# A change to a kernel

A Trainium2 kernel in Tile. Each change is traced through the code before it is run; then its result is given, and at the end why.

## The inputs

From the reference program:

~~~python
kernel_name = 'mk_prb_d2_jaxref_r4_b881b1'
~~~

The reference program's inputs, by name, type and shape:

~~~text
L0_attn_x: float32 [2, 2048, 256]
L0_attn_W_in: float32 [768, 256]
L0_attn_W_out: float32 [256, 256]
L0_attn_W_g1: float32 [128, 256]
L0_attn_W_g2: float32 [256, 128]
L0_attn_ln_w: float32 [256]
L0_ffn_weight: float32 [256, 256]
L0_ffn_bias: float32 [256]
L1_attn_Wq: float32 [256, 256]
L1_attn_bq: float32 [256]
L1_attn_Wk: float32 [256, 256]
L1_attn_bk: float32 [256]
L1_attn_Wv: float32 [256, 256]
L1_attn_bv: float32 [256]
L1_attn_Wf: float32 [256, 256]
L1_attn_bf: float32 [256]
L1_ffn_gate_W: float32 [8, 256]
L1_ffn_W_gate: float32 [8, 1024, 256]
L1_ffn_W_up: float32 [8, 1024, 256]
L1_ffn_W_down: float32 [8, 256, 1024]
~~~

## The kernel

This version passes the check below. Parts that the changes do not touch are left out, as marked.

~~~python
import math
from collections import deque
from contextlib import ExitStack
from functools import partial
from types import SimpleNamespace
import numpy as np
import concourse.bass as bass
import concourse.tile as tile
from concourse import bass_isa, mybir
from concourse._compat import with_exitstack
F32 = mybir.dt.float32
BF16 = mybir.dt.bfloat16
# ... lines 13 to 17 left out
P = 128
B, N, E = 2, 2048, 256
NT = B * N // P
TPB = N // P
ST = 512
NSTRIP = B * N // ST
HG = 2
# ... lines 25 to 29 left out
QT = 256
# ... lines 31 to 39 left out
NFULL = (2 * B * N + NE * (BS // 2 - 1)) // BS
# ... lines 41 to 67 left out
class LayerNorm:
# ... lines 69 to 74 left out
    def see(self, src, first, begin=lambda ins: ins):
# ... lines 76 to 79 left out
        for i in range(n):
            self.nc.vector.bn_aggr(self.mv[:, first + i, :], st[:, i, :])
    def apply(self, dst, src, eps=LN_EPS):
# ... lines 83 to 87 left out
        for i in range(4):
            nc.vector.tensor_scalar(
                dst[:, i, :], src[:, i, :], mv[:, i, 0:1], rstd[:, i : i + 1],
                ALU.subtract, ALU.mult,
# ... lines 92 to 113 left out
def mx_steps(nc, pool, src, v, scales, pin=lambda ins: ins, begin=lambda ins: ins):
# ... lines 115 to 133 left out
    nc.vector.scalar_tensor_tensor(nr, pw, 1.5 * 2.0**20, r, ALU.mult, ALU.subtract)
# ... lines 135 to 299 left out
class Projections:
# ... lines 301 to 330 left out
    def queries_keys(self, s, xT, pool, psum, mm):
# ... lines 332 to 334 left out
        for j in range(2):
            for g in range(2):
# ... lines 337 to 350 left out
                squares.append(square)
        return squares
    def greatest(self, s, squares, psum, mm):
        ps = psum.tile([P, ST], F32, tag="mm", name="norm_ps")
# ... lines 355 to 378 left out
def layer0(ctx, tc, a, acc, spans, c, operands, projections, besides):
# ... lines 380 to 385 left out
    ps_s = ctx.enter_context(tc.tile_pool(name="l0ps_s", bufs=2, space=PSUM))
    def mm(*args, **kwargs):
        tc.keep_in_program_order(nc.tensor.matmul(*args, **kwargs))
# ... lines 389 to 410 left out
    sums = load("sums", early(2, P), a["sums"], nc.scalar)
# ... lines 412 to 454 left out
    class Strip:
        def __init__(self, s):
# ... lines 457 to 459 left out
            self.first = s % (NSTRIP // B) == 0
            self.last = (s + 1) % (NSTRIP // B) == 0
# ... lines 462 to 499 left out
        def quantise(self, begin=lambda ins: ins):
# ... lines 501 to 503 left out
            for i in range(2):
                v = p1.tile([P, 2 * E], F32, tag="mx_v", name="mx_v", bufs=2)
                self.xd.append(v.rearrange("p (c e) -> p c e", e=E))
# ... lines 507 to 512 left out
        def queries_begin(self):
            self.q = p2.tile([P, HG, ST], F32, tag="q", name="q")
            found = []
            for h in range(HG):
# ... lines 517 to 526 left out
                found.append((ps, ls))
            self.found = []
            for h, (ps, ls) in enumerate(found):
                cs = ps_m.tile([P, 4, P], F32, tag="mm", name="c_ps")
                for n in range(4):
                    mm(
                        cs[:, n, :], lhsT=self.soft[:, n, h * P : (h + 1) * P], rhs=sums[:, 0, :],
# ... lines 534 to 539 left out
                self.found.append((ps, ls, cs))
        def queries_end(self):
            for h, (ps, ls, cs) in enumerate(self.found):
                arg = p2.tile([P, 4, P], F32, tag="arg", name="arg")
                tc.keep_in_program_order(nc.vector.tensor_tensor(arg, cs, ls, ALU.subtract))
# ... lines 545 to 552 left out
        def keys(self):
            self.kt = p2.tile([P, 4, E], F32, tag="kt", name="kt", bufs=1)
            for n2 in range(2):
                ps = ps_m.tile([P, 2, E], F32, tag="mm", name="k_ps")
                for n in range(2):
                    mm(
                        ps[:, n, :], lhsT=sums[:, 1, :], rhs=self.soft[:, 2 * n2 + n, :],
# ... lines 560 to 562 left out
                nc.vector.tensor_tensor(
                    part, ps, self.logit[:, 2 * n2 : 2 * n2 + 2, :], ALU.subtract
# ... lines 565 to 630 left out
        def keep(self, n):
            nonlocal kept
            if not (self.last and n == 3):
# ... lines 634 to 636 left out
        def chunk(self, n):
            nonlocal state, kept
            both = ps_s.tile([P, 2, HG, P], F32, tag="sm", name="o_ds_ps")
            o_ps, ds_ps = both[:, 0, :, :], both[:, 1, :, :]
            none = self.first and n == 0
            final = self.last and n == 3
# ... lines 643 to 685 left out
        def sum_up(self):
            self.norm = LayerNorm(nc, p2, expo, "2")
            for n2 in range(2):
                ps = ps_m.tile([P, 2, E], F32, tag="mm", name="y_ps")
# ... lines 690 to 740 left out
        after = strips[s + 1] if s + 1 < NSTRIP else None
        later = strips[s + 2] if s + 2 < NSTRIP else None
        before = strips[s - 1] if s else None
# ... lines 744 to 809 left out
def general_layer0(ctx, tc, a, acc, xn2T, la, c):
# ... lines 811 to 817 left out
    ps_s = ctx.enter_context(tc.tile_pool(name="l0ps_s", bufs=2, space=PSUM))
# ... lines 819 to 847 left out
        ps = ps_m.tile([P, 2, P], F32, tag="mm", name="wtr")
# ... lines 849 to 854 left out
    for s in range(NSTRIP):
# ... lines 856 to 893 left out
        ps = ps_m.tile([P, ST], F32, tag="mm", name="g1_ps")
# ... lines 895 to 991 left out
        for c2 in range(2):
            ps = ps_m.tile([P, 2, E], F32, tag="mm", name="y_ps")
# ... lines 994 to 1023 left out
class Sinkhorn:
    def __init__(self, nc, pool, psum, la, ones_mat):
        self.nc, self.pool, self.psum, self.la, self.ones_mat = nc, pool, psum, la, ones_mat
# ... lines 1027 to 1032 left out
    def take(self, t, axis):
        t = t.unsqueeze(axis).to_broadcast([P, NT, NE])
        self.nc.vector.tensor_tensor(self.la, self.la, t, ALU.subtract)
    def rows(self):
# ... lines 1037 to 1039 left out
        first = self.done == 0
        if first:
# ... lines 1042 to 1050 left out
        if first:
# ... lines 1052 to 1071 left out
def general_attention(ctx, tc, a, acc, xn2T, la, c, routing):
# ... lines 1073 to 1077 left out
    ps_o = ctx.enter_context(tc.tile_pool(name="l1ps_o", bufs=2, space=PSUM))
# ... lines 1079 to 1099 left out
    for i in range(2):
        t = w.tile([P, 4, HR], F32, tag=f"nmax{i}", name=f"nmax{i}")
        nc.vector.memset(t, 0.0)
        nmax.append(t)
# ... lines 1104 to 1142 left out
    def maxima(g, qt, qa, ka):
        forward = g < NG // 2
        for qs in range(4):
# ... lines 1146 to 1176 left out
            pending.append((qa, q0, nm))
    def attend(g, qt, qa, ka, va):
# ... lines 1179 to 1189 left out
        for n, kb in enumerate(kbs):
# ... lines 1191 to 1213 left out
            late.append((n, kb, c0, c1, pt))
# ... lines 1215 to 1226 left out
    def project_out(b, g, qt, o_sb):
        for q2 in range(2):
            ps = ps_m.tile([P, 2, E], F32, tag="mm", name="y_ps")
# ... lines 1230 to 1272 left out
def by_columns(multiply, out, left, *args, **how):
    for r in range(0, left.shape[1], HR):
        multiply(out[r : r + HR], left[:, r : r + HR], *args, **how)
class DirectSinkhorn:
    def __init__(self, nc, vector, pool, psum, la, pi, grown, ones_mat):
        self.nc, self.vector = nc, vector
        self.pool, self.psum, self.ones_mat = pool, psum, ones_mat
        self.la, self.pi, self.grown = la, pi, grown
    def steps(self):
# ... lines 1282 to 1285 left out
        vector.tensor_tensor(
            self.la, self.la, rmax.unsqueeze(2).to_broadcast(full), ALU.subtract
# ... lines 1288 to 1329 left out
def _units():
    tiles = QT // P
    def pieces_of(way, group, r, qt):
# ... lines 1333 to 1335 left out
        for j in range(1, tiles * (N // QT - 1 - qt if way else qt) + 1):
            width = min(QT, reach - 1 - P * (j - 1))
            if width > 0:
                width = -(-width // 32) * 32
                kb = qt * tiles + tiles - 1 + j if way else qt * tiles - j
                found.append((kb, QT - width if way else 0, width, None))
# ... lines 1342 to 1345 left out
    for r in range(4):
        row = deque()
        for n, ((b, way, qt), group, bank) in enumerate(parts):
            row.append((n, deque(pieces_of(way, group, r, qt))))
        rows.append(row)
    units = []
    done, begun = [[None] * len(parts) for _ in range(4)], set()
    while any(rows):
        this = len(units)
        left, masks = [deque() for _ in range(4)], []
        for r, row in enumerate(rows):
            at = slots = 0
            while row and at < WIDE:
# ... lines 1359 to 1362 left out
                first = (r, n) not in begun
# ... lines 1364 to 1386 left out
                left[r].append((r, *parts[n], kb, q0, q0 + now, at, first, not found))
                if diagonal is not None:
                    m0, m1 = max(diagonal, 0), min(diagonal + P, now)
                    if m0 < m1:
                        masks.append((r, parts[n][0][1], at + m0, m1 - m0, m0 - diagonal))
# ... lines 1392 to 1394 left out
        while any(left):
# ... lines 1396 to 1398 left out
            pieces.append(piece)
        ended = [part for n, part in enumerate(parts)
                 if all(d[n] is not None for d in done) and max(d[n] for d in done) == this]
        units.append((pieces, widths, masks, ended))
# ... lines 1403 to 1406 left out
):
# ... lines 1408 to 1410 left out
    ps_o = ctx.enter_context(tc.tile_pool(name="aps_o", bufs=1, space=PSUM))
# ... lines 1412 to 1424 left out
        ps = ps_m.tile([P, E], F32, tag="mm", name="b_ps")
# ... lines 1426 to 1435 left out
    def decide():
# ... lines 1437 to 1461 left out
        ps = ps_m.tile([1, P + 1], F32, tag="mm", name="d_ps")
# ... lines 1463 to 1469 left out
        both = p2.tile([1, P // 2], F32, tag="dboth", name="dboth")
        vector.tensor_tensor(both, row[:, 0 : P // 2], row[:, P // 2 : P], ALU.mult)
        vector.tensor_scalar(both, both, 0.98 * LIMIT**2, None, ALU.is_le)
        ok = p2.tile([1, 1], F32, tag="dok", name="dok")
        vector.tensor_reduce(ok, both, AX.X, ALU.min)
# ... lines 1475 to 1494 left out
        ps = ps_m.tile([P, 2, E], F32, tag="mm", name="f_ps")
# ... lines 1496 to 1503 left out
    def scores(pieces, widths):
        pt = p2.tile([P, 4, WIDE], F32, tag="pt", name="pt", bufs=4)
        scs = [ps_m.tile([P, WIDE], F32, tag="mm", name="sc") if width else None for width in widths]
        for r, (b, way, qt), group, bank, kb, q0, q1, at, first, last in pieces:
# ... lines 1508 to 1524 left out
    def weighted_sums(pieces, pt):
        for r, (b, way, qt), group, bank, kb, q0, q1, at, first, last in pieces:
            h, to = group * 4 + r, (1 - group) * QT
            nc.tensor.matmul(
                sums[bank][r * HR : (r + 1) * HR, to + q0 : to + q1],
                lhsT=values[b, way][:, kb, h * VC : h * VC + HR], rhs=pt[:, r, at : at + q1 - q0],
                start=first, stop=last,
            )
    units = _units()
    sums = [ps_o.tile([P, 2 * QT], F32, tag=f"o{n}", name="o_ps") for n in range(2)]
# ... lines 1535 to 1538 left out
    def add_up():
        pieces, pt, ended = waiting.popleft()
        weighted_sums(pieces, pt)
        for step, group, bank in ended:
# ... lines 1543 to 1545 left out
            vector.transpose(
                copies[step][:, group].rearrange("p j c -> p (j c)"), sums[bank][:, part]
            )
            if group:
                if len(chores) > 1:
                    do_chore()
                chores.append(normalise(*step, copies.pop(step)))
# ... lines 1553 to 1567 left out
    def rooms(name, n, shape, dt=F32):
# ... lines 1569 to 1590 left out
        rest = partial(large, "pt", 3)
        by_tile = partial(lambda t: t.rearrange("p (i r) -> p i r", r=P))
        if name == "xT":
            return by_tile(rest()[:, 3 * ST :] if n % 2 else early[:, 0:ST])
        if name == "xt":
            room = early[:, (2 + n % 2) * 2 * P : (3 + n % 2) * 2 * P]
            if n % 4 > 1:
                room = (routing.first, routing.second)[n % 2].rearrange("p t e -> p (t e)")
# ... lines 1599 to 1613 left out
        if name.endswith("_ps"):
            pool, tag = (ps_o, f"o{n % 2}") if name == "y_ps" else (ps_m, "mm")
# ... lines 1616 to 1619 left out
    ahead = experts.todo[0:2]
    for n, (pieces, widths, masks, ended) in enumerate(units):
# ... lines 1622 to 1643 left out
        before = len(chores)
        waiting.append((pieces, pt, ended))
# ... lines 1646 to 1667 left out
class Routing:
    def __init__(self, tc, vector, pool, a, c, group):
# ... lines 1670 to 1680 left out
        self.tri, self.pidx, self.bidx, self.eidx, self.before, self.rows = (
            self.constants.values()
        )
        self.weights = self.rows[:, :, 0:NE]
        self.first, self.second = (
            pool.tile([P, NT, NE], F32, tag=name, name=name) for name in ("first", "second")
# ... lines 1687 to 1694 left out
    def steps(self, pool, psum, pi):
        nc, vector = self.nc, self.vector
        first, second = self.first, self.second
# ... lines 1698 to 1720 left out
        part = tile_("sk_part", [P, NT, NE], tag="sk_part")
        for r, mark, to in ((0, first, self.weights), (1, second, part)):
# ... lines 1723 to 1728 left out
        both = tile_("both", [P, NT, NE], tag="sk_rank")
        vector.tensor_tensor(both, first, second, ALU.add)
        yield
        flat = both.rearrange("p t e -> p (t e)")
# ... lines 1733 to 1738 left out
        vector.tensor_tensor(
            place.rearrange("p t e -> p (t e)"), in_front[:, 0, :],
            upto.rearrange("p t e -> p (t e)"), ALU.subtract,
# ... lines 1742 to 1777 left out
        vector.tensor_tensor(start, end[:, 0, :], full, ALU.subtract)
        vector.tensor_scalar(start, start, float(BS), None, ALU.mult)
        away = tile_("away", [P, NE])
        vector.tensor_tensor(away, end[:, 1, :], small, ALU.subtract)
# ... lines 1782 to 1799 left out
        for to, mark in zip(self.places, (first, second)):
# ... lines 1801 to 1864 left out
    def sends(self):
        gpsimd = InOrder(self.tc, self.nc.gpsimd)
        for t in range(NT):
            for to in self.places:
# ... lines 1869 to 1873 left out
                self.c.sent.append(send.name)
# ... lines 1875 to 1880 left out
                self.tc.add_manual_dep(
# ... lines 1882 to 1885 left out
                    reason="the first waits for the table's rows to be laid",
                )
                yield
class Block:
    def __init__(self, e, n, b):
        self.e, self.n, self.b = e, n, b
        self.tiles, self.rows, self.first = NC, BS, b * BS
# ... lines 1893 to 1907 left out
    def load_places(self):
        self.at = self.e.rooms("at", self.n, [P, NC, RW])
        load = self.e.nc.sync.dma_start(
            out=self.at,
            in_=self.e.c.table[self.first : self.first + self.rows, :].rearrange(
# ... lines 1913 to 1921 left out
        nc, rooms, keep = self.e.nc, self.e.rooms, self.e.tc.keep_in_program_order
        self.to = rooms("to", self.n, [P, NC], I32)
# ... lines 1924 to 1934 left out
    def combine(self, u, part=range(4)):
# ... lines 1936 to 1938 left out
        s1, s2, s4 = (e.rooms("combo", 3 * u + n, [P, ST]) for n in range(3))
        sums = (
            (s1, up[0], up[1], ALU.add), (up[0], gate[0], up[0], ALU.subtract),
            (s2, s1, gate[0], ALU.subtract), (s4, gate[1], s2, ALU.subtract),
        )
        for n in part:
            e.vector.tensor_tensor(*sums[n])
        self.factors[u] = (gate[0], gate[1], s4, up[1], s1, s2, up[0])
    def open_rows(self):
        e, vector = self.e, self.e.vector
        ps = e.rooms("x_ps", self.n, [P, 2 * BS]).rearrange("p (i r) -> p i r", r=P)
# ... lines 1950 to 1954 left out
        vector.tensor_tensor(t, x[:, 1:3, :], x[:, 0:2, :], ALU.subtract)
        vector.tensor_tensor(s[:, 0, :], x[:, 2, :], t[:, 0, :], ALU.subtract)
        vector.tensor_tensor(s[:, 1, :], x[:, 3, :], s[:, 0, :], ALU.subtract)
        x11, x22, x21 = x[:, 0, :], x[:, 2, :], x[:, 3, :]
        self.turned = (x11, x21, x22, s[:, 1, :], t[:, 0, :], s[:, 0, :], t[:, 1, :])
    def hidden(self, others, meanwhile):
        e = self.e
        self.hT = e.rooms("hT", self.n, [P, NFC, BS])
        for u in range(2):
# ... lines 1964 to 1966 left out
            def product(n, ps, first=False, last=False):
                for f in range(4):
                    e.tensor.matmul(
                        ps[:, f, :], lhsT=self.factors[u][n - 1][:, f * P : (f + 1) * P],
                        rhs=self.turned[n - 1], start=first and f == 0, stop=last and f == 3, skip_group_check=True,
                    )
            sg = e.rooms("sg", u, [P, 2, 4, P])
            one, two = (self.hT[:, 4 * u : 4 * u + 4, c * P : (c + 1) * P] for c in range(2))
            product(1, w, first=True)
            e.scalar.copy(sg[:, 0], w)
            product(2, z, first=True, last=True)
# ... lines 1978 to 1980 left out
            product(6, w)
            e.scalar.copy(sg[:, 1], w)
            e.scalar.activation(sg[:, 0], sg[:, 0], AF.Silu)
            product(5, v, first=True)
            next(others, None)
            product(7, w)
# ... lines 1987 to 1991 left out
            product(4, w, last=True)
            e.vector.tensor_tensor(one, sg[:, 0], w, ALU.mult)
            product(3, v, last=True)
# ... lines 1995 to 1998 left out
    def add_rows(self, apart=False):
        y = self.e.rooms("y", self.n, [P, NC, E])
        if apart:
            parts = [self.e.rooms("y_ps", self.n + c, [P, ST])[:, 0:E] for c in range(NC)]
        else:
            ps = self.e.rooms("y_ps", self.n, [P, NC * E]).rearrange("p (c d) -> p c d", c=NC)
# ... lines 2005 to 2010 left out
                    )
                    if n < NFC - 2 or c < NC - 1 and not apart:
                        yield
                if apart and half:
                    self.send(c, parts[c], y, f"block {self.b}")
        if not apart:
            for c in range(NC):
                self.send(c, parts[c], y)
        yield
    def multiply(self, c, ps, chunks, begins, ends):
        for fc in chunks:
            self.e.tensor.matmul(
                ps, lhsT=self.hT[:, fc, c * P : (c + 1) * P], rhs=self.wd[:, fc, :],
                start=begins and fc == 0, stop=ends and fc == NFC - 1,
            )
    def send(self, c, ps, y, group=None):
        e = self.e
        e.nc.vector.scalar_tensor_tensor(
            y[:, c, :], ps, self.wt[:, c : c + 1], e.c.half_bias, ALU.mult, ALU.add
        )
        self.scatter(c, y, group)
    def scatter(self, c, y, group=None):
        e = self.e
        send = e.nc.gpsimd.indirect_dma_start(
            out=e.out, in_=y[:, c, :], in_offset=None,
            out_offset=bass.IndirectOffsetOnAxis(ap=self.to[:, c : c + 1], axis=0),
            compute_op=ALU.add,
        ).ins
        if group and c:
            e.tc.declare_no_dep(send, group=group, reason="no row is in two of a block's tiles")
        if group:
            e.tc.add_to_no_dep_group(group, send)
            if e.latest:
                e.tc.add_manual_dep(
                    send, e.latest,
                    mybir.DependencyInfo(mybir.DependencyClass.Sync, mybir.DependencyReason.DATA),
                    reason="the same row may be in another block",
                )
        else:
            e.latest = send.name
class Expert:
    def __init__(self, e, k):
        self.e, self.k, self.factors = e, k, {}
    def load_gate_up(self, u, parts=range(4)):
        if not u:
            self.w = self.e.rooms("wgateup", self.k, [P, 4 * FF])
            self.wgu = self.w.rearrange("p (j c f) -> p j c f", j=2, c=2)
        rows = self.e.a["wgateup"][self.k * P : (self.k + 1) * P, :]
        for n in parts:
            at = slice(n * FF + u * ST, n * FF + (u + 1) * ST)
            self.e.tc.keep_in_program_order(
                self.e.nc.sync.dma_start(out=self.w[:, at], in_=rows[:, at])
            )
    def load_down(self):
        w = self.e.rooms("wdown", self.k, [P, NFC * E])
        rows = self.e.a["wdown"][self.k * P : (self.k + 1) * P, :]
        self.e.tc.keep_in_program_order(self.e.nc.sync.dma_start(out=w, in_=rows))
        self.wd = w.rearrange("p (c d) -> p c d", c=NFC)
    combine = Block.combine
    def turn_down(self):
        vector = self.e.vector
        (b11, b12), (b21, b22) = (
            [self.wd[:, 4 * u : 4 * u + 4, h * P : (h + 1) * P] for h in range(2)] for u in range(2)
        )
        t1, t2, t3, t4 = (
            self.e.rooms("down_t", 4 * self.k + n, [P, ST]).rearrange("p (f d) -> p f d", d=P)
            for n in range(4)
        )
        vector.tensor_tensor(t1, b12, b11, ALU.subtract)
        vector.tensor_tensor(t2, b22, t1, ALU.subtract)
        vector.tensor_tensor(t3, b22, b12, ALU.subtract)
        vector.tensor_tensor(t4, b21, t2, ALU.subtract)
        self.parts = (b11, b21, b22, t4, t1, t2, t3)
class OwnBlock(Block):
    def __init__(self, e, n, b):
        super().__init__(e, n, b)
        self.expert = e.experts[n // OWN]
        self.factors = self.expert.factors
    @property
    def wd(self):
# ... lines 2091 to 2098 stand in the diff
        s1, s2, s3, s4 = (
# ... lines 2100 to 2109 stand in the diff
            yield from super().add_rows(True)
# ... lines 2111 to 2118 stand in the diff
                e.tensor.matmul(
                    to, lhsT=self.parts[n - 1][:, f, :], rhs=self.expert.parts[n - 1][:, f, :],
                    start=first and f == 0, stop=last and f == 3, skip_group_check=True,
                )
        def put(c, half, src, more):
            e.vector.scalar_tensor_tensor(
                y[:, c, half], src, self.wt[:, c : c + 1], more[:, half], ALU.mult, ALU.add
            )
        bias = e.c.half_bias
        product(1, w, first=True)
        put(0, left, w, bias)
        yield
        product(2, z, last=True)
        put(0, left, z, y[:, 0, :])
        yield
# ... lines 2134 to 2140 stand in the diff
        put(1, right, v, y[:, 1, :])
        yield
        product(4, w, last=True)
        put(1, left, w, bias)
        self.scatter(1, y)
        yield
        product(3, v, last=True)
        put(0, right, v, y[:, 0, :])
        self.scatter(0, y)
        yield
class Group:
    def __init__(self, e, g):
        self.e, self.g = e, g
        self.b = NFULL + 4 * g
        self.first = NFULL * BS + g * P
        self.tiles = [slice(r * SB, (r + 1) * SB) for r in range(4)]
    def gather(self, name, part):
        e = self.e
        rows, first = (e.c.wpart[:, part, :], NFULL) if name == "wgateup" else (e.c.wrow, 0)
        self.w = e.rooms("group_w", 0, [P, 4, 2 * FF])
        for r in range(4):
            e.nc.gpsimd.indirect_dma_start(
                out=self.w[:, r, :], out_offset=None,
                in_=e.a[name].rearrange("r (j f) -> (r j) f", f=2 * FF),
                in_offset=bass.IndirectOffsetOnAxis(
                    ap=rows[:, self.b + r - first : self.b + r - first + 1], axis=0
                ),
            )
    def load(self):
        self.at = self.e.rooms("group_at", 0, [P, RW])
        load = self.e.nc.sync.dma_start(
            out=self.at, in_=self.e.c.table[self.first : self.first + P, :]
        )
        self.e.tc.keep_in_program_order(load)
        self.e.await_rows(load)
        self.gather("wgateup", 0)
    def fetch_rows(self):
        nc, rooms, at, keep = self.e.nc, self.e.rooms, self.at, self.e.tc.keep_in_program_order
        self.to = rooms("group_to", 0, [P, 5], I32)
        keep(nc.vector.tensor_copy(self.to[:, 4:5], at[:, NE:]))
        keep(nc.vector.tensor_copy(self.to[:, 0:4], self.e.c.nowhere))
        for r, rows in enumerate(self.tiles):
            keep(nc.vector.tensor_copy(self.to[rows, r : r + 1], at[rows, NE:]))
        by = rooms("group_by", 0, [P, NE])
        keep(nc.vector.tensor_tensor(
            by, at[:, 0:NE], self.e.c.mine[:, NFULL + self.g, :], ALU.mult
        ))
        self.wt = rooms("group_wt", 0, [P, 1])
        keep(nc.vector.tensor_reduce(self.wt, by, AX.X, ALU.add))
        self.xb = rooms("group_b", 0, [P, E])
        self.e.gather_rows(self.xb, self.to[:, 4:5])
    def open_rows(self):
        nc, rooms, xb, keep = self.e.nc, self.e.rooms, self.xb, self.e.tc.keep_in_program_order
        ps = rooms("h_ps", 0, [P, 2 * BS])
        for c in range(2):
            keep(nc.tensor.transpose(
                ps[:, c * P : (c + 1) * P], xb[:, c * P : (c + 1) * P], self.e.c.ident
            ))
        self.xT = rooms("group_x", 0, [P, 2 * P])
        nc.scalar.copy(self.xT, ps[:, 0 : 2 * P])
    def products(self, part):
        for half in range(2):
            ps = self.e.rooms("h_ps", half, [P, 2 * BS])
            for c in range(2):
                for r, rows in enumerate(self.tiles):
                    at = c * FF + half * ST
                    self.e.nc.tensor.matmul(
                        ps[rows, :], lhsT=self.xT[:, c * P + r * SB : c * P + (r + 1) * SB],
                        rhs=self.w[:, r, at : at + ST], start=c == 0, stop=c == 1,
                    )
            yield slice(half * ST, (half + 1) * ST), ps
    def gate(self):
        self.h = self.e.rooms("group_s", 0, [P, FF])
        for part, ps in self.products(0):
            self.e.nc.scalar.activation(self.h[:, part], ps, AF.Silu)
        self.gather("wgateup", 1)
    def up(self):
        for part, ps in self.products(1):
            self.e.nc.vector.tensor_tensor(self.h[:, part], self.h[:, part], ps, ALU.mult)
        self.gather("wdown", 0)
    def turn(self):
        self.hT = []
        for half in range(2):
# ... lines 2224 to 2229 left out
            self.hT.append(self.e.rooms("group_h", half, [P, ST]))
# ... lines 2231 to 2233 left out
        ps = self.e.rooms("h_ps", 0, [P, 2 * BS])[:, 0:E]
# ... lines 2235 to 2253 left out
class Experts:
    block = Block
    def __init__(self, tc, a, out, c, rooms, blocks, groups):
        self.tc, self.nc, self.a, self.out, self.c = tc, tc.nc, a, out, c
        self.tensor, self.vector, self.scalar = (
            InOrder(tc, engine) for engine in (self.nc.tensor, self.nc.vector, self.nc.scalar)
        )
        self.rooms, self.latest = rooms, None
        self.experts = [Expert(self, k) for k in range(NE)]
        self.todo = [self.block(self, n, b) for n, b in enumerate(blocks)]
        self.between = deque()
        at = 3
        for g in groups:
            for behind, step in Group(self, g).steps():
                at += behind
                self.between.append((at, step))
            at += 1
    def gather_rows(self, to, at):
        self.nc.gpsimd.indirect_dma_start(
            out=to, out_offset=None, in_=self.c.normed,
            in_offset=bass.IndirectOffsetOnAxis(ap=at, axis=0),
        )
    def await_rows(self, load):
        while self.c.sent:
            self.tc.add_manual_dep(
                load.ins, self.c.sent.pop(),
                mybir.DependencyInfo(mybir.DependencyClass.Sync, mybir.DependencyReason.DATA),
                reason="the rows of the table that are loaded",
            )
    def run(self, begun=None):
        todo, between = self.todo, self.between
        if todo and begun is None:
            for block in todo[0:2]:
                block.load()
                block.load_down()
                block.fetch_rows()
            todo[0].combine(0)
            todo[0].open_rows()
        for n, block in enumerate(todo):
            if n + 2 < len(todo):
                todo[n + 2].load()
            self.bring(n)
            last = n + 1 == len(todo)
            others = todo[n - 1].add_rows() if n else begun or iter(())
            if last:
                others = self.closing(others, block)
            for part, _ in enumerate(block.hidden(others, self.meanwhile(n))):
                if part == 1 and n + 2 < len(todo):
                    todo[n + 2].fetch_rows()
                if part == 2 and not last:
                    todo[n + 1].open_rows()
            for _ in others:
                pass
            self.behind(n)
            while between and between[0][0] <= n and not last:
                between.popleft()[1]()
        for _, step in between:
            step()
    def bring(self, n):
        pass
    def meanwhile(self, n):
        todo = self.todo
        return (
            partial(todo[n].combine, 1),
            partial(todo[n + 1].combine, 0) if n + 1 < len(todo) else lambda: None,
        )
    def behind(self, n):
        if n + 2 < len(self.todo):
            self.todo[n + 2].load_down()
    def closing(self, others, block):
        while next(others, others) is None:
            next(others, None)
            yield
        yield from block.add_rows(apart=True)
class OwnExperts(Experts):
    block = OwnBlock
    def bring(self, n):
        k, part = divmod(n, OWN)
        if k + 1 < NE and part < 2:
            self.experts[k + 1].load_gate_up(part)
        elif k + 1 < NE and part == 2:
            self.experts[k + 1].load_down()
# ... lines 2336 to 2341 stand in the diff
            second.append(self.experts[0].turn_down)
        if part + 1 == OWN and k + 1 < NE:
            first.append(self.experts[k + 1].turn_down)
            second.append(partial(self.experts[k + 1].combine, 0))
# ... lines 2346 to 2352 stand in the diff
    for kind in ((blocks, ()), ((), groups)):
        with tc.tile_pool(name="moe", bufs=2) as p2, tc.tile_pool(
            name="moeps", bufs=2, space=PSUM
        ) as psum:
            def rooms(name, n, shape, dt=F32):
                pool = psum if name.endswith("_ps") else p2
                return pool.tile(shape, dt, tag=name, name=name, bufs=bufs.get(name, 2))
            Experts(tc, a, out, c, rooms, *kind).run()
def _constants():
    f32 = np.float32
    c = {"ident": np.eye(P, dtype=f32)}
    s, t = np.arange(P)[:, None], np.arange(P)[None, :]
    lvl = np.zeros((P, LEVELS + 1, P), np.int32)
    lvl[:, 0, :] = s == t
    for n in range(LEVELS):
        lvl[:, n + 1, :] = ((s >> (n + 1)) == (t >> (n + 1))) & ((s >> n) % 2 == 0) & ((t >> n) % 2 == 1)
    c["lvl"] = lvl
    mask = np.zeros((P, 2, P), f32)
    mask[:, 0, :][t > s] = NEG_INF
    mask[:, 1, :][t < s] = NEG_INF
    c["mask"] = mask
    c["keepmask"] = np.where(mask == 0, np.float32(3e38), np.float32(0))
    c["pos"] = np.stack([np.arange(N) - CENTER, np.ones(N)]).astype(f32)
    sel = np.zeros((P, P), f32)
    for h in range(4):
        sel[h * HR + HD, h * HR : (h + 1) * HR] = 1.0
    c["sel"] = sel
    to = ((s <= t) * 1 - (s <= 63)).astype(f32)
    c["sums"] = np.stack([-to, to - (s == t)], 1)
    c["sums"][:, 0, 63] = (s[:, 0] <= 63) * -1.0
    c["upto"] = (s <= t).astype(f32)
    own = np.zeros((P, HR), f32)
    own[np.arange(P), np.arange(P) // HD] = 1.0
    c["own"] = own
    c["tri"] = (s < t).astype(f32)
    c["pidx"] = np.arange(P, dtype=f32)[:, None]
    c["spare"] = np.zeros((P, E), f32)
    c["places"] = np.zeros((ROWS, RW), f32)
    c["places"][:, NE] = SPARE + np.arange(ROWS) % BS
    c["rows"] = np.zeros((P, NT, RW), f32)
    c["rows"][:, :, NE] = np.arange(NT)[None, :] * P + np.arange(P)[:, None]
    own = np.concatenate([np.arange(NFULL), np.arange(NSMALL)])
    c["bidx"] = np.broadcast_to(own[None, :, None], (P, NBLK, NE)).astype(f32)
    c["eidx"] = np.broadcast_to(np.arange(NE)[None, :], (P, NE)).astype(f32)
    c["before"] = np.tile((np.arange(NE)[None, :] < np.arange(NE)[:, None]).reshape(1, -1), (P, 1)).astype(f32)
    return c
def _slopes():
    half = H1 // 2
    base = np.float32(24.0 ** (1.0 / half))
    return (np.float32(1.0) / base ** np.arange(1, half + 1, dtype=np.float32)).astype(np.float32)
def _bias_rows():
    slopes = _slopes()
    high = (slopes.view(np.int32) & np.int32(~0xFFF)).view(np.float32)
    low = slopes - high
    pos = (np.arange(N) - CENTER).astype(np.float32)
    q, k = np.ones((2, H1, KR - HD, N), np.float32)
    q[:, 4] = -SHIFT
    for h in range(H1):
        sign = np.float32(1.0 if h < H1 // 2 else -1.0)
        for r, part in ((0, high[h % len(high)]), (2, low[h % len(low)])):
            q[h, r] = -sign * part * pos
            k[h, r + 1] = sign * part * pos
    return q, k
def _alibi_rows():
    half = H1 // 2
    slopes = _slopes()
    high = (slopes.view(np.int32) & np.int32(~0xFFF)).view(np.float32)
    low = slopes - high
    q, k = np.zeros((2, H1, HR), np.float32), np.zeros((2, H1, HR), np.float32)
    inv = np.float32(HD**0.5)
    for h in range(H1):
        sign = np.float32(1.0 if h < half else -1.0)
        for r, part in ((0, high[h % half]), (2, low[h % half])):
            q[0, h, r] = -sign * part * inv
            k[1, h, r] = 1.0
            q[1, h, r + 1] = inv
            k[0, h, r + 1] = sign * part
        k[1, h, 20] = 1.0
    return q, k
def _heads(w, at):
# ... lines 2433 to 2499 left out
~~~

## The check

Each version is built for the chip and then run in the instruction-level simulator with its race detector on. The run must end, and the outputs must be finite and agree with the reference within bounds. A version can fail by a data race, a semaphore race, a deadlock, NaN or inf, wrong values, a read of memory that it has not written, or a refusal by the build. The simulator fills memory that was never written with NaN and refuses most reads of bytes that still belong to an earlier tile. Tile gives a tile its slot at its first write; tiles of one tag take their slots in the order in which the code first writes them, while other ready work may be reordered; a deadlock over slots is found when the kernel is built.

## Change 1, to the kernel above

~~~diff
--- before.py
+++ after.py
@@ -2091,8 +2091,7 @@
         return self.expert.wd
     def load(self):
         self.load_places()
-    def sums(self):
-        vector = self.e.vector
+    def sums(self, part):
         (a11, a12), (a21, a22) = (
             [self.hT[:, 4 * u : 4 * u + 4, c * P : (c + 1) * P] for u in range(2)] for c in range(2)
         )
@@ -2100,10 +2099,11 @@
             self.e.rooms("hidden_s", n, [P, ST]).rearrange("p (f r) -> p f r", r=P)
             for n in range(4)
         )
-        vector.tensor_tensor(s1, a21, a22, ALU.add)
-        vector.tensor_tensor(s2, s1, a11, ALU.subtract)
-        vector.tensor_tensor(s3, a11, a21, ALU.subtract)
-        vector.tensor_tensor(s4, a12, s2, ALU.subtract)
+        for args in (
+            ((s1, a21, a22, ALU.add), (s2, s1, a11, ALU.subtract)),
+            ((s3, a11, a21, ALU.subtract), (s4, a12, s2, ALU.subtract)),
+        )[part]:
+            self.e.vector.tensor_tensor(*args)
         self.parts = (a11, a12, s4, a22, s1, s2, s3)
     def add_rows(self, apart=False):
         if apart:
@@ -2111,8 +2111,8 @@
             return
         e = self.e
         y = e.rooms("y", self.n, [P, NC, E])
-        ps = e.rooms("y_ps", self.n, [P, ST])
-        w, z, v = (ps[:, n * P : (n + 1) * P] for n in range(3))
+        w, both = (e.rooms("y_ps", n, [P, ST]) for n in range(2))
+        w, z, v = w[:, 0:P], both[:, 0:P], both[:, P : 2 * P]
         left, right = slice(0, P), slice(P, E)
         def product(n, to, first=False, last=False):
             for f in range(4):
@@ -2134,7 +2134,7 @@
         product(6, w)
         put(0, right, w, bias)
         yield
-        product(5, v)
+        product(5, v, last=True)
         yield
         product(7, w)
         put(1, right, w, bias)
@@ -2336,6 +2336,8 @@
     def meanwhile(self, n):
         k, part = divmod(n, OWN)
         first, second = [], []
+        if n:
+            first.append(partial(self.todo[n - 1].sums, 1))
         if part == 0:
             first.append(partial(self.experts[k].combine, 1))
         if n == 0:
@@ -2346,7 +2348,7 @@
         return [lambda steps=steps: [step() for step in steps] for steps in (first, second)]
     def behind(self, n):
         if n + 1 < len(self.todo):
-            self.todo[n].sums()
+            self.todo[n].sums(0)
 def layer1_experts(tc, a, out, c, blocks, groups):
     bufs = {"wgateup": 3, "wdown": 3, "xb": 3, "y": 2, "at": 5, "by": 5, "wt": 5, "to": 5,
             "h_ps": 4, "group_w": 1, "combo": 6, "xt": 4}
~~~

### Trace

1. The diff, hunk by hunk.
 - `OwnBlock.sums` gains `part`. Part 0 issues s1 and s2, part 1 issues s3 and s4. Both calls ask `rooms("hidden_s", n, [P, ST])` for n = 0..3 and set `self.parts`.
 - The body becomes an indexed pair of argument tuples on `self.e.vector`.
 - `add_rows` asks for two PSUM rooms, `y_ps` 0 and 1. `w` is columns 0:128 of the first; `z` and `v` are columns 0:128 and 128:256 of the second. Before, all three lay in one room chosen by `self.n`.
 - `product(5, v)` gains `last=True`.
 - `meanwhile(n)` prepends `self.todo[n - 1].sums` with part 1 for n > 0.
 - `behind(n)` calls `sums(0)` only.

2. Split of the sums, arithmetic. Part 0: s1 = a21 + a22, s2 = s1 - a11. Part 1: s3 = a11 - a21, s4 = a12 - s2. The same four results appear in the same relative order. Every operand is a view of `hT` or of a `hidden_s` room, both inputs of each tensor_tensor cover 128 partitions and 4 x 128 columns, so shape and engine are legal.

3. Does the second call of `rooms("hidden_s", ...)` return the same memory? If it made new tiles, s2 would be unwritten when s4 reads it. `rooms` in the fused path has lines 1569 to 1590 and 1599 to 1613 left out. The visible parts return slices of standing buffers such as `early[:, 0:ST]`, but the branch for `hidden_s` is not printed. This stays open.

4. When is part 1 traced relative to its readers? `parts` is (a11, a12, s4, a22, s1, s2, s3). Products 1 and 2 read a11 and a12, 6 reads s2, 5 reads s1, 7 reads s3, 4 reads a22, 3 reads s4. So part 1 must be traced before the fifth resumption of `add_rows`. For n = 0 nothing is added: `if n:` is false and `others` belongs to no earlier block. For n = 1, `behind(0)` has issued part 0 of block 0, and `meanwhile(1)` holds part 1 of block 0. Where `hidden` calls the first entry lies in lines 1978 to 1980, 1987 to 1991 or 1995 to 1998, all left out.

5. The last trip is tighter. `closing` advances `others` twice per resumption, so product 7 would be reached on the third `next`. One `next(others, None)` is printed per u, after `product(5, v, first=True)`; the others are hidden. A stale s3 is possible there, but the printed lines do not decide it. The last block's own rows take `super().add_rows(True)`, which uses `hT` and `self.wd` and needs no sums; `behind` guards the last n.

6. PSUM rooms next. By `pool, tag = (ps_o, f"o{n % 2}") if name == "y_ps"`, room 0 uses tag `o0` and room 1 uses `o1`. `ps_o` has bufs=1, so these are two different slots of one 2 KiB bank each ([P, 512] fp32 = 2048 bytes). The space does not grow. Both tags existed already: `sums = [ps_o.tile([P, 2 * QT], F32, tag=f"o{n}", ...)`.

7. Could reuse of both banks by every block deadlock? Block n's y_ps tiles are first written by product 1 and product 2. The preceding block's generator is drained before the next block's begins. The readers of the older tiles are puts issued earlier. No cycle appears from the printed lines, only less overlap.

8. Now the accumulate flags. `product` passes `start=first and f == 0, stop=last and f == 3`. The calls in `add_rows`, all printed or in the diff, are: `product(1, w, first=True)`, `product(2, z, last=True)`, `product(6, w)`, `product(5, v, last=True)`, `product(7, w)`, `product(4, w, last=True)`, `product(3, v, last=True)`. Only product 1 has `first=True`. So the only start matmul of the whole set goes to `w`.

9. What did that start do before? The Trainium skill's PSUM page says a first_mm matmul clears the written bits of the whole 2 KiB bank on the quadrants it writes, and a matmul without it overwrites where the bit is clear and adds where it is set. With w, z and v in one bank, product 1 f=0 cleared bits 0:512. Product 2 f=0 then found z's bits clear and overwrote; f=1..3 added. v worked likewise. That is how the unflagged z and v were correct.

10. After the change, product 1 f=0 clears bank `o0` only. Bank `o1` holds z and v and receives no start from any of the seven products. What are its bits? For the first block through this method, `o1` was last written by the attention's `weighted_sums` into `sums[1]`, or by another user of y_ps; those matmuls set the bits, and reading by VectorE does not clear them. So product 2 f=0 adds a12 times its factor onto old contents of columns 0:128, and `put(0, left, z, y[:, 0, :])` carries that sum into y.

11. A middle trip: block n+1 finds z = old + M2(n), all bits set, and gets old + M2(n) + M2(n+1). v in columns 128:256 similarly carries old + M5(n) + M3(n) into M5(n+1). `put(1, right, v, ...)` and `put(0, right, v, ...)` then write the excess to the output by `scatter`. Does anything else clear `o1` between blocks? `hidden` takes its own rooms in lines 1964 to 1966, not printed. The final `apart` rows do start their matmuls, with `start=begins and fc == 0`, but only for the last block, too late for the others.

12. Does `last=True` on product 5 help? Per the same page, last_mm has no effect on the bits. `product(3, v, last=True)` still adds to M5 as intended. `skip_group_check=True` also means that the group check raises nothing about a group without a start.

13. Does the excess show as NaN or as a refused read? Bank `o1` was written earlier by matmuls and holds finite attention sums or expert products, so the additions are finite. The stale bytes belong to an earlier tile when y_ps is a fresh tile. The accumulation goes through the matmul's output; once product 2 has written z, the put reads bytes of the current tile. Whether the simulator counts the accumulate as a read is the remaining doubt.

14. Weighing. The certain fault on every schedule is the missing start in the second bank: z and v accumulate onto leftovers, and expert rows come out wrong by whole products. The open points in steps 3 and 5 could give an unwritten or stale read but rest on unseen lines. The forecast is finite wrong values, with a refused stale read as second choice.

Verdict before the run: it gives wrong values (chance of passing: 5 in 100).

### Result

The version read memory that it had not written, or went out of bounds.

~~~text
RuntimeError: Attempt to read data for psum tensor y_ps_10229 (id: 990) accessed memory that's potentially conflicting with
  - o_ps_3649 (line 1534, id: 324)
~~~

## Trying a fix

Steps 8 to 10 found it. `y_ps_10229` (id 990) is the second room, tag `o1`; `o_ps_3649` (id 324, line 1534) is `sums[1]`, whose bytes product 2's unflagged accumulate reads. `z`, first in its bank, needs the start; that also clears the bits for `v`.

~~~diff
--- before.py
+++ after.py
@@ -2129,5 +2129,5 @@
         put(0, left, w, bias)
         yield
-        product(2, z, last=True)
+        product(2, z, first=True, last=True)
         put(0, left, z, y[:, 0, :])
         yield
~~~

With the start, product 2 overwrites `z` and clears the bits of the bank on all quadrants, so product 5 overwrites `v` and product 3 adds to it. Product 5 must stay unflagged or flagged harmlessly; `w` lies in the other bank. No space is added. Two doubts rest on left-out lines: whether the second `hidden_s` request returns the memory of the first, and whether `s3` is written before product 7 on the last, doubled trip. Chance of passing: 83 in 100.

The patched version passed the check.

The run bears out the missing start in the second bank. The patch cures it and keeps the two banks and the split of `sums`; the patched version was not run on a chip. Both doubts about left-out lines led to no failure.

## Why change 1 failed

The refusal follows from the checker's ownership rule, stated with the check, together with the accumulate rule on the Trainium skill's PSUM page, which step 9 gives. Before the change, `w`, `z` and `v` shared the one bank that `product(1, w, first=True)` cleared, so no other product needed a start.

A chip would be harmed (not run). By the page's accumulate rule, product 2 would add to stale sums with no error.

The trace in hindsight. Steps 8 to 10 hold. Step 13 chose the wrong symptom. It reasoned that "once product 2 has written z, the put reads bytes of the current tile" and left as "the remaining doubt" whether an accumulate counts as a read.

The check states that the simulator "refuses most reads of bytes that still belong to an earlier tile". `product` passes `start=first and f == 0`, so the matmul at f = 0 of product 2 already needs the old value at each set bit, before any put. The new `y_ps` tile in `o1` had no earlier write of its own there. That pointed to a refused read rather than wrong values.

Step 14 therefore ranked the two wrongly: the refused read comes before any output exists to compare. Step 11's block-to-block sums describe what hardware would do, provided that no left-out line puts a start into `o1` between blocks. The doubts of steps 3 and 5 about the split of `sums` are no failure in this check: the patched version keeps that split and passed.

To carry over. When a change moves accumulation regions from one PSUM bank to two, check that the first matmul into each bank, on each 32-partition quadrant used, carries a start, or that VectorE zeroes the region first and no matmul there carries one. Where the old bits are set and nothing has yet written the new tile, an unstarted first matmul reads the earlier tile's bytes, so this checker refuses it before any value is compared.
